# A change to a kernel

A Trainium2 kernel in Tile for eight cores. Each change is traced through the code before it is run; then its result is given, and at the end why.

## The inputs

From the reference program:

~~~python
kernel_name = 'mk_prb_d1_jaxref_r8_56cd9b'
~~~

The reference program's inputs, by name, type and shape, before any split over the cores:

~~~text
L0_attn_query: bfloat16 [16, 512, 128]
L0_attn_W_qkv: bfloat16 [384, 128]
L0_attn_b_qkv: bfloat16 [384]
L0_attn_W_out: bfloat16 [128, 128]
L0_attn_b_out: bfloat16 [128]
L0_attn_quantum_weights: bfloat16 [4, 8, 8]
L0_attn_photonic_phases: bfloat16 [16, 128]
L0_attn_entanglement_gates: bfloat16 [3, 8, 4]
L0_attn_superposition_logits: bfloat16 [4]
L0_ffn_Wg: bfloat16 [128, 8]
L0_ffn_W1: bfloat16 [8, 128, 512]
L0_ffn_b1: bfloat16 [8, 512]
L0_ffn_W2: bfloat16 [8, 512, 128]
L0_ffn_b2: bfloat16 [8, 128]
~~~

## The kernel

This version passes the check below. Parts that the changes do not touch are left out, as marked.

~~~python
import math
import concourse.bass as bass
import concourse.tile as tile
from concourse import mybir
from concourse.libnrt import PhysicalAddress, get_dma_mask_from_physical, logical_to_physical_core_id
from concourse.masks import make_identity
F32 = mybir.dt.float32
BF16 = mybir.dt.bfloat16
U16 = mybir.dt.uint16
I32 = mybir.dt.int32
AF = mybir.ActivationFunctionType
OP = mybir.AluOpType
AX = mybir.AxisListType
PI = math.pi
def input_shard_spec():
    return {"L0_attn_query": (("core_a", "core_b", "hbm"), None, None)}
def kernel(tc: tile.TileContext, ins: dict, outs: list) -> None:
    nc = tc.nc
    v, s, g, t, sy = nc.vector, nc.scalar, nc.gpsimd, nc.tensor, nc.sync
    ins = {k: h[:] for k, h in ins.items()}
    x = ins["L0_attn_query"].flatten_outer_dims()
    out = outs[0][:].flatten_outer_dims()
    with (
        tc.tile_pool(name="con", bufs=1) as con,
        tc.tile_pool(name="wk", bufs=2) as wk,
        tc.tile_pool(name="hp", bufs=2, space=bass.MemoryType.PSUM) as hp,
        tc.tile_pool(name="fp", bufs=2, space=bass.MemoryType.PSUM) as fp,
        tc.tile_pool(name="ap", bufs=4, space=bass.MemoryType.PSUM) as ap,
    ):
        def C(shape, dt, name, tag=None):
            return con.tile(shape, dt, name=name, tag=tag or name)
        idf = C([128, 128], F32, "idf")
        make_identity(nc, idf[:])
        idb = C([128, 128], BF16, "idb")
# ... lines 35 to 54 left out
        b1 = C([8, 512], BF16, "b1")
        sy.dma_start(out=b1[:], in_=ins["L0_ffn_b1"])
        b2 = C([64, 128], BF16, "b2")
        b2i = ins["L0_ffn_b2"]
        sy.dma_start(out=b2[:], in_=bass.AP(b2i.tensor, b2i.offset, [[128, 8], [0, 8], [1, 128]]))
        sl = C([128, 4], BF16, "sl")
        sy.dma_start(out=sl[:], in_=ins["L0_attn_superposition_logits"].partition_broadcast(128))
        wout = C([128, 128], BF16, "wout")
        sy.dma_start(out=wout[:], in_=ins["L0_attn_W_out"])
        bo = C([1, 128], BF16, "bo")
        sy.dma_start(out=bo[:], in_=ins["L0_attn_b_out"].unsqueeze(0))
        w1 = C([128, 8, 512], BF16, "w1")
        w1d = ins["L0_ffn_W1"].rearrange("e c h -> c e h")
        w2 = C([128, 8, 4, 128], BF16, "w2")
        w2d = ins["L0_ffn_W2"].rearrange("e (p b) c -> p e b c", b=4)
        for e in range(0, 8, 2):
            sy.dma_start(out=w1[:, e:e + 2, :], in_=w1d[:, e:e + 2, :])
# ... lines 72 to 77 left out
        v.memset(eps[:], 1e-5)
        ones = C([1, 128], BF16, "ones")
        g.memset(ones[:], 1.0)
        qbd = C([128, 2, 4, 8, 128], BF16, "qbd")
        mg = C([128, 4], F32, "mg")
        v.tensor_reduce(out=mg[:], in_=idf[:].rearrange("p (a g d) -> p g a d", a=2, g=4), axis=AX.XY, op=OP.add)
        mq = C([128, 8], F32, "mq")
        v.tensor_reduce(out=mq[:], in_=idf[:].rearrange("p (h q j) -> p q h j", h=2, q=8), axis=AX.XY, op=OP.add)
        md = C([128, 8], F32, "md")
        v.tensor_reduce(out=md[:], in_=idf[:].rearrange("p (q d) -> p q d", q=8), axis=AX.X, op=OP.add)
        def rsqrt(dst, a, n, its=2):
            yy = wk.tile([128, n], F32, name="yy", tag="yy%d" % n, bufs=1)
            v.tensor_scalar(dst.bitcast(I32), a.bitcast(I32), 1, None, OP.logical_shift_right)
            v.tensor_scalar(dst.bitcast(I32), dst.bitcast(I32), -1.0, 1597463007.0, OP.mult, OP.add)
            for _ in range(its):
                v.tensor_tensor(yy[:], dst, dst, OP.mult)
                v.scalar_tensor_tensor(yy[:], yy[:], -0.5, a, OP.mult, OP.mult)
                v.scalar_tensor_tensor(dst, yy[:], 1.5, dst, OP.add, OP.mult)
# ... lines 96 to 107 left out
        xn = C([128, 8, 128], F32, "xn")
# ... lines 109 to 113 left out
        wqkT = C([128, 256], BF16, "wqkT")
        wvT = C([128, 128], F32, "wvT")
        wps = ap.tile([128, 3, 128], BF16, name="wps", tag="a")
# ... lines 117 to 122 left out
        b1p = hp.tile([128, 4, 8], BF16, name="b1p", tag="h")
# ... lines 124 to 133 left out
        xg16 = xT16[:].rearrange("c (p g) -> c g p", g=8)
        for hh in range(2):
            xp = ap.tile([128, 4, 128], F32, name="xp", tag="a")
# ... lines 137 to 164 left out
        MG = 12582912.0
# ... lines 166 to 168 left out
        PIF = 3.1415925
        v.tensor_scalar(ang[:], ang[:], PIF, -PIF, OP.min, OP.max)
        T = C([128, 91], F32, "T")
        with tc.issue_after(xci.ins):
            sin = s.activation(T[:], ang[:], AF.Sin)
        lam = C([128, 2, 3, 7], F32, "lam")
        v.tensor_scalar(lam[:].rearrange("p a b c -> p (a b c)"), T[:, 44:86], math.sqrt(2.0), -1.0, OP.mult, OP.add)
        le0 = C([128, 2, 7], F32, "le0")
        v.tensor_tensor(le0[:], lam[:, :, 0, :], T[:, 0:14].rearrange("p (c i) -> p c i", c=2), OP.mult)
        Td = T[:, 20:44].rearrange("p (k c h) -> p k c h", k=2, c=2)
        nsd = C([128, 2, 6], F32, "nsd")
        v.tensor_scalar_mul(nsd[:], Td[:, :, 1, :], -1.0)
        kap = C([128, 4], F32, "kap")
        v.tensor_tensor(kap[:], T[:, 87:91], T[:, 87:91], OP.mult)
        v.tensor_scalar(kap[:], kap[:], -0.0225, 0.0625, OP.mult, OP.add)
        dr = C([128, 47, 128], BF16, "dr", "D9")
        dg = dr[:, 0:20]
        for h in range(6):
            for j, col in enumerate((Td[:, 0, 0, h:h + 1], Td[:, 0, 1, h:h + 1], nsd[:, 0, h:h + 1])):
                g.tensor_scalar(dg[:, j * 6 + h, :], idb[:], col, 1.0, OP.mult, OP.mult)
        for c in range(2):
            g.tensor_scalar(dg[:, 18 + c, :], idb[:], T[:, 14 + c:15 + c], 1.0, OP.mult, OP.mult)
        P2 = C([128, 2, 64], BF16, "P2")
        for c in range(2):
            v.tensor_tensor(P2[:, c], idb[:, 0:64], idb[:, 64:128], OP.add)
        cf = C([128, 27, 2], F32, "cf")
        v.tensor_copy(cf[:, 0:6, :].rearrange("p h c -> p c h"), Td[:, 1])
        v.tensor_copy(cf[:, 6:12, 0], nsd[:, 1])
        v.tensor_copy(cf[:, 6:12, 1], Td[:, 1, 0])
        v.tensor_copy(cf[:, 12:14, :], T[:, 16:20].rearrange("p (k c) -> p k c", c=2))
        for m in (0, 6):
            v.tensor_tensor(cf[:, 14 + m:20 + m, :].rearrange("p h c -> p c h"), cf[:, m:m + 6, :].rearrange("p h c -> p c h"),
                            lam[:, :, 2, 0:6], OP.mult)
        v.tensor_tensor(cf[:, 26, :], cf[:, 12, :], lam[:, :, 2, 6], OP.mult)
        rt = dr[:, 20:47]
        rt4 = rt.rearrange("p m (c x) -> p m c x", c=2)
        for eng, m0, m1 in ((v, 14, 27), (g, 0, 14)):
            eng.tensor_tensor(rt4[:, m0:m1], P2[:].unsqueeze(1).to_broadcast([128, m1 - m0, 2, 64]),
                              cf[:, m0:m1, :].unsqueeze(3).to_broadcast([128, m1 - m0, 2, 64]), OP.mult)
        swp = C([128, 128], BF16, "swp")
        v.tensor_copy(swp[:, 0:64], idb[:, 64:128])
        v.tensor_scalar_mul(swp[:, 64:128], idb[:, 0:64], -1.0)
        qk16 = C([128, 16, 8, 16], BF16, "qk16", "Q4")
        sq = C([128, 8, 256], F32, "sq", "S16")
        ss = C([128, 8, 16], F32, "ss")
        nr = C([128, 8, 16], F32, "nr")
        pjs = []
        for pr in range(4):
            pj = ap.tile([128, 2, 256], F32, name="pj", tag="a")
            pjs.append(pj)
            t.matmul(pj[:], ones[:], bq[:, 0:256].unsqueeze(1).to_broadcast([1, 2, 256]), start=True, stop=False)
            for bb in range(2):
                t.matmul(pj[:, bb, :], xg16[:, pr * 2 + bb], wqkT[:], start=False, stop=(bb == 1))
            s.activation(sq[:, pr * 2:pr * 2 + 2, :], pj[:], AF.Square)
            ssr = v.tensor_reduce(out=ss[:, pr * 2:pr * 2 + 2, :],
                            in_=sq[:, pr * 2:pr * 2 + 2, :].rearrange("p b (h d) -> p b h d", d=16), axis=AX.X, op=OP.add)
        tmp = C([128, 8, 1024], BF16, "tmp")
        gate, last = [sin], [sin]
        def experts():
            def second(n, e, hT):
                fo = fp.tile([128, 512], F32, name="fo", tag="f")
                for hb in range(4):
                    t.matmul(fo[:], w2[:, e, hb, :], hT[:, hb, :], start=(hb == 0), stop=(hb == 3))
                v.tensor_tensor(tmp[:, e, n * 512:n * 512 + 512], fo[:], cwB[:, e, n * 512:n * 512 + 512], OP.mult)
            prev = None
            for n in range(2):
                for e in range(8):
                    w1r = w1[:, e, :].rearrange("c (p b) -> c b p", b=4)
                    hT = wk.tile([128, 4, 512], BF16, name="hT", bufs=3)
                    with tc.issue_after(gate[0].ins):
                        for hb in range(4):
                            hps = hp.tile([128, 512], F32, name="hps", tag="h")
                            t.matmul(hps[:], w1r[:, hb, :], xT16[:, n * 512:n * 512 + 512], start=True, stop=True)
                            last[0] = s.activation(hT[:, hb, :], hps[:], AF.Gelu, bias=b1t[:, hb, e:e + 1])
                    if prev:
                        second(*prev)
                    prev = (n, e, hT)
                    yield
            second(*prev)
        ffn = experts()
        def pump(n=1):
            for _ in range(n):
                next(ffn, None)
        pump()
        gps = fp.tile([128, 8, 8], F32, name="gps", tag="f")
        for q in range(8):
            t.matmul(gps[:, q, :], xT32[:, q * 128:q * 128 + 128], wg[:], start=True, stop=True)
        vn = C([128, 8, 128], F32, "vn")
        sqv = C([128, 8, 128], F32, "sqv")
        ssv = C([128, 8, 8], F32, "ssv")
        nrv = C([128, 8, 8], F32, "nrv")
        for hh in range(2):
            pv = fp.tile([128, 4, 128], F32, name="pv", tag="f")
            t.matmul(pv[:], ones[:], bq[:, 256:384].unsqueeze(1).to_broadcast([1, 4, 128]), start=True, stop=False)
            for b in range(4):
                t.matmul(pv[:, b, :], xg32[:, hh * 4 + b], wvT[:], start=False, stop=(b == 3))
            s.copy(vn[:, hh * 4:hh * 4 + 4, :], pv[:])
            s.activation(sqv[:, hh * 4:hh * 4 + 4, :], pv[:], AF.Square)
        ssf = ss[:].rearrange("p a b -> p (a b)")
        v.tensor_scalar_max(ssf, ssf, 1e-24)
        rsqrt(nr[:].rearrange("p a b -> p (a b)"), ssf, 128)
        for pr in range(4):
            qkm = v.tensor_tensor(qk16[:, :, pr * 2:pr * 2 + 2, :].rearrange("p h b d -> p b h d"),
                            pjs[pr][:].rearrange("p b (h d) -> p b h d", d=16),
                            nr[:, pr * 2:pr * 2 + 2, :].unsqueeze(3).to_broadcast([128, 2, 16, 16]), OP.mult)
        with tc.issue_after(qkm.ins):
            gs = C([128, 8, 8], F32, "gs")
            v.tensor_copy(gs[:], gps[:])
            m1 = C([128, 8], F32, "m1")
            m2 = C([128, 8], F32, "m2")
            v.tensor_reduce(out=m1[:], in_=gs[:], axis=AX.X, op=OP.max)
            eq = C([128, 8, 8], F32, "eq")
            v.tensor_tensor(eq[:], gs[:], m1[:].unsqueeze(2).to_broadcast([128, 8, 8]), OP.is_equal)
            v.scalar_tensor_tensor(gs[:], eq[:], -1e30, gs[:], OP.mult, OP.add)
            v.tensor_reduce(out=m2[:], in_=gs[:], axis=AX.X, op=OP.max)
            eq2 = C([128, 8, 8], F32, "eq2")
            v.tensor_tensor(eq2[:], gs[:], m2[:].unsqueeze(2).to_broadcast([128, 8, 8]), OP.is_equal)
            v.tensor_tensor(m1[:], m1[:], m2[:], OP.subtract)
            s.activation(m1[:], m1[:], AF.Tanh, scale=0.5)
# ... lines 288 to 290 left out
            cwq = cw[:].rearrange("p e q -> p q e")
            v.tensor_tensor(eq[:], eq[:], m1[:].unsqueeze(2).to_broadcast([128, 8, 8]), OP.mult)
            v.tensor_tensor(eq2[:], eq2[:], m2[:].unsqueeze(2).to_broadcast([128, 8, 8]), OP.mult)
            cwi = v.tensor_tensor(cwq, eq[:], eq2[:], OP.add)
            cwp = fp.tile([64, 128], F32, name="cwp", tag="f")
            t.transpose(cwp[:], cw[:].rearrange("p e q -> p (e q)"), idf[:])
            cwT = C([64, 128], BF16, "cwT")
            s.copy(cwT[:], cwp[:])
            cwd = tc.dram_tile([64, 128], BF16, name="cwd")
            sy.dma_start(out=cwd[:, :], in_=cwT[:])
            cwB = C([128, 8, 1024], BF16, "cwB", "S16")
            for e in range(0, 8, 2):
                sy.dma_start(out=cwB[:, e:e + 2].rearrange("p e m -> p (e m)"),
                             in_=cwd[e * 8:e * 8 + 16, :].rearrange("a b -> (a b)").partition_broadcast(128))
        with tc.issue_after(cwi.ins):
            for hh in range(2):
                v.tensor_reduce(out=ssv[:, hh * 4:hh * 4 + 4, :],
                                in_=sqv[:, hh * 4:hh * 4 + 4, :].rearrange("p b (h d) -> p b h d", d=16), axis=AX.X, op=OP.add)
            ssvf = ssv[:].rearrange("p a b -> p (a b)")
            v.tensor_scalar_max(ssvf, ssvf, 1e-24)
            rsqrt(nrv[:].rearrange("p a b -> p (a b)"), ssvf, 64)
        X = C([128, 8, 2, 128], BF16, "X", "xn")
        X2 = C([128, 7, 256], BF16, "X2")
        for hh in range(2):
            xp2 = ap.tile([128, 4, 2, 128], BF16, name="xp2", tag="a")
            for h4 in range(4):
                h = hh * 4 + h4
                for w in range(2):
                    t.transpose(xp2[:, h4, w, :], qk16[:, w * 8 + h].rearrange("p g d -> p (g d)"), idb[:])
            v.tensor_copy(X[:, hh * 4:hh * 4 + 4], xp2[:])
            n = 4 - hh
            s.activation(X2[:, hh * 4:hh * 4 + n, :], xp2[:, 0:n].rearrange("p a b c -> p a (b c)"), AF.Square)
        pump(2)
        Y3 = C([128, 3, 2, 8, 128], BF16, "Y3")
        Xf = X[:].rearrange("p h w q -> p h (w q)")
        groups = ((0, 4), (4, 7))
        def group_tiles(name, n):
            return [wk.tile([128, n, h1 - h0, 256], BF16, name="%s%d" % (name, gi), bufs=1) for gi, (h0, h1) in enumerate(groups)]
        F = group_tiles("F", 2)
        Y = wk.tile([128, 2, 7, 256], BF16, name="Y")
        for gi, (h0, h1) in enumerate(groups):
            for c in range(2):
                for i in range(h0, h1):
                    fi = (v, g)[c].tensor_scalar(F[gi][:, c, i - h0, :], X2[:, i, :], le0[:, c, i:i + 1],
                                            T[:, c * 7 + i:c * 7 + i + 1], OP.mult, OP.add)
            for c in range(2):
                v.tensor_tensor(Y[:, c, h0:h1], F[gi][:, c], Xf[:, h0 + 1:h1 + 1, :], OP.mult)
        sg = C([128, 8, 16], F32, "sg")
        vs = C([128, 8, 8, 16], BF16, "vs")
        for k in range(2):
            S2 = group_tiles("S2", 2)
            F = group_tiles("F", 2)
            ct = group_tiles("ct", 1)
            for gi, h0, h1 in ((0, 0, 2), (0, 2, 4), (1, 4, 7)):
                o = gi * 4
                s.activation(S2[gi][:, :, h0 - o:h1 - o, :].rearrange("p c h n -> p c (h n)"),
                             Y[:, :, h0:h1, :].rearrange("p c h n -> p c (h n)"), AF.Square)
                cth = ct[gi][:, 0, h0 - o:h1 - o]
                v.tensor_tensor(cth, S2[gi][:, 0, h0 - o:h1 - o], S2[gi][:, 1, h0 - o:h1 - o], OP.add)
                if k == 1:
                    n = min(h1, 6) - h0
                    for c in range(2):
                        v.tensor_tensor(F[gi][:, c, h0 - o:h0 - o + n], cth[:, 0:n], Y[:, c, h0 + 1:h0 + n + 1, :], OP.mult)
                    if h1 == 7:
                        v.tensor_tensor(F[gi][:, 0, 2, :], cth[:, 2], Xf[:, 7, :], OP.mult)
                else:
                    for c in range(2):
                        for i in range(h0, h1):
                            fi = (v, g)[c].tensor_scalar(F[gi][:, c, i - o, :], ct[gi][:, 0, i - o, :],
                                                         lam[:, c, 1, i:i + 1], 1.0, OP.mult, OP.add)
            Yn = wk.tile([128, 2, 7, 256], BF16, name="Y") if k == 0 else None
            pump()
            if k == 0:
                for h in range(7):
                    z = ap.tile([128, 2, 256], F32, name="z", tag="a")
                    for b in range(2):
                        if h == 6:
                            t.matmul(z[:, b, :], dg[:, 18 + b, :], Xf[:, 7, :], start=True, stop=True)
                        else:
                            t.matmul(z[:, b, :], dg[:, b * 6 + h, :], Y[:, 0, h + 1, :], start=True, stop=False)
                            t.matmul(z[:, b, :], dg[:, (12, 0)[b] + h, :], Y[:, 1, h + 1, :], start=False, stop=True)
                    v.tensor_tensor(Yn[:, :, h, :], F[h // 4][:, :, h % 4, :], z[:], OP.mult)
            else:
                for h0, gh in [(h0, gh) for h0 in (0, 2, 4, 6) for gh in range(2)]:
                    lo = slice(gh * 64, gh * 64 + 64)
                    gi, o = h0 // 4, h0 % 4
                    z = ap.tile([128, 2, 2, 128], F32, name="z", tag="a")
                    for i in range(2):
                        h = h0 + i
                        if h == 7:
                            mm = [(13, Xf[lo, 7, :])]
                        elif h == 6:
                            mm = [(12, Xf[lo, 7, :]), (26, F[gi][lo, 0, 2, :])]
                        else:
                            mm = [(c * 6 + h, Y[lo, c, h + 1, :]) for c in range(2)]
                            mm += [(14 + c * 6 + h, F[gi][lo, c, o + i, :]) for c in range(2)]
                        for j, (m, rhs) in enumerate(mm):
                            zl = t.matmul(z[:, i].rearrange("p w q -> p (w q)"), rt[lo, m, :], rhs, start=(j == 0), stop=(j == len(mm) - 1))
                    (s.copy, v.tensor_copy)[gh](Y3[:, 0:2, gh, h0:h0 + 2, :].rearrange("p w h q -> p h w q"), z[:])
                    if o == 2:
                        hs = slice(h0 - 2, h0 + 2)
                        kp = ap.tile([128, 512], F32, name="kp", tag="a")
                        t.matmul(kp[:], swp[:], Y3[:, 1, gh, hs, :], start=True, stop=True)
                        s.copy(Y3[:, 2, gh, hs, :], kp[:].rearrange("p (h q) -> p h q", h=4))
                        if gh == 1:
                            for g4 in (3, 0, 1, 2):
                                if g4 == 3:
                                    g.tensor_scalar(qbd[:, :, g4, hs], Y3[:, 0, :, hs, :], mg[:, g4:g4 + 1], 1.0, OP.mult, OP.mult)
                                else:
                                    v.tensor_scalar(qbd[:, :, g4, hs], Y3[:, 0, :, hs, :], mg[:, g4:g4 + 1], None, OP.mult)
            Y = Yn
            with tc.issue_after(fi.ins):
                for hh in range(2):
                    b4 = slice(hh * 4, hh * 4 + 4)
                    if k == 0:
                        g.tensor_tensor(vn[:, b4].rearrange("p b (h d) -> p b h d", d=16),
                                        vn[:, b4].rearrange("p b (h d) -> p b h d", d=16),
                                        nrv[:, b4].unsqueeze(3).to_broadcast([128, 4, 8, 16]), OP.mult)
                        v.tensor_reduce(out=sg[:, b4], in_=vn[:, b4].rearrange("p b (h d) -> p b d h", d=16), axis=AX.X, op=OP.add)
                        v.tensor_scalar(sg[:, b4], sg[:, b4], 0.0, 2.0, OP.is_ge, OP.mult)
                        v.tensor_scalar_add(sg[:, b4], sg[:, b4], -1.0)
                    else:
                        g.tensor_tensor(vs[:, :, b4].rearrange("p h g d -> p g h d"),
                                        vn[:, b4].rearrange("p g (h d) -> p g h d", d=16),
                                        sg[:, b4].unsqueeze(2).to_broadcast([128, 4, 8, 16]), OP.mult)
            pump()
        with tc.issue_after(zl.ins):
            VL = C([128, 8, 2, 8, 8], BF16, "VL")
            vp = ap.tile([128, 8, 128], BF16, name="vp", tag="a")
            for h in range(8):
                t.transpose(vp[:, h, :], vs[:, h].rearrange("p g d -> p (g d)"), idb[:])
            vpr = vp[:].rearrange("p j (q x hf) -> p hf x q j", q=8, hf=2)
            for hf in range(2):
                s.copy(VL[:, :, hf], vpr[:, hf])
        wor = C([128, 8, 128], BF16, "wor")
        wor8 = C([128, 8, 8, 16], BF16, "wor8")
        v.tensor_copy(wor8[:], wout[:].rearrange("o (i d) -> o i d", d=16).unsqueeze(2).to_broadcast([128, 8, 8, 16]))
        for hh in range(2):
            wops = ap.tile([128, 4, 128], F32, name="wops", tag="a")
            for i4 in range(4):
                i = hh * 4 + i4
                t.matmul(wops[:, i4, :], wor8[:, i].rearrange("o q d -> o (q d)"), idb[:], start=True, stop=True)
            v.tensor_scalar(wor[:, hh * 4:hh * 4 + 4], wops[:], T[:, 86:87], None, OP.mult)
        slm = C([128, 1], F32, "slm")
        v.tensor_reduce(out=slm[:], in_=sl[:], axis=AX.X, op=OP.max)
        sup = C([128, 4], F32, "sup")
        v.tensor_scalar(sup[:], sl[:], slm[:], None, OP.subtract)
# ... lines 438 to 441 left out
        def soft(sb, after):
            sqs = sqss[sb]
            A = wk.tile([128, 32, 8], F32, name="A", bufs=2)
            sqv = sqs[:].rearrange("p g a b c -> p (g a) b c")
            v.tensor_tensor(A[:], sqv[:, :, 0, :], sqv[:, :, 1, :], OP.add)
            mx = wk.tile([128, 32], F32, name="mx", bufs=2)
            v.tensor_reduce(out=mx[:], in_=A[:], axis=AX.X, op=OP.max)
            v.tensor_tensor(A[:], A[:], mx[:].unsqueeze(2).to_broadcast([128, 32, 8]), OP.subtract)
            E_ = wk.tile([128, 4, 32, 8], F32, name="E_", tag="Y")
            Z = wk.tile([128, 128], F32, name="Z", bufs=2)
            with tc.issue_after(after.ins):
                for c in range(4):
                    ei = s.activation(E_[:, c], A[:], AF.Exp, scale=kap[:, c:c + 1])
            Ev = E_[:].rearrange("p c n j -> p (c n) j")
            v.tensor_reduce(out=Z[:], in_=Ev, axis=AX.X, op=OP.add)
            v.reciprocal(Z[:], Z[:])
            evi = v.tensor_tensor(Ev, Ev, Z[:].unsqueeze(2).to_broadcast([128, 128, 8]), OP.mult)
            if sb == 0:
                with tc.issue_after(ei.ins):
                    ei = s.activation(sup[:], sup[:], AF.Exp)
                    with tc.issue_after(evi.ins):
                        v.tensor_reduce(out=sm[:], in_=sup[:], axis=AX.X, op=OP.add)
                        v.reciprocal(sm[:], sm[:])
                        v.tensor_scalar(sup[:], sup[:], sm[:], None, OP.mult)
                        v.tensor_scalar_mul(e6[:], sup[:], 1e-6)
            return Ev, ei
        def root(Ev, after):
            w16 = wk.tile([128, 4, 2, 128], BF16, name="w16", bufs=2)
            with tc.issue_after(after.ins):
                r = s.activation(w16[:].rearrange("p a b c -> p (a b c)"), Ev.rearrange("p a b -> p (a b)"), AF.Sqrt, bias=e12[:])
            w16s.append(w16)
            return r
        sqss, w16s = [], []
        for sb in range(2):
            sqs = C([128, 2, 16, 2, 8], F32, "sqs%d" % sb, ("X2", "sqv")[sb])
            sqss.append(sqs)
            sps = [ap.tile([128, 16, 16], F32, name="sp%d" % gh, tag="a") for gh in range(2)]
            for col in range(16):
                if sb == 0 and col % 8 == 4:
                    pump()
                if sb == 1 and col == 4:
                    pump()
                hf, q = col // 8, col % 8
                for gh in range(2):
                    for tt in range(4):
                        p = q * 16 + sb * 8 + tt * 2 + hf
                        sl_ = t.matmul(sps[gh][tt * 32:tt * 32 + 32, col, :], qbd[:, gh, :, :, p].rearrange("p a b -> p (a b)"),
                                       Y3[:, 1:3, gh, :, p], start=True, stop=True)
            for gh in range(2):
                sqa = s.activation(sqs[:, gh].rearrange("p a b c -> p (a b c)"), sps[gh][:].rearrange("p a b -> p (a b)"), AF.Square)
            if sb == 0:
                Ev0, gate[0] = soft(0, sqa)
            else:
                r0 = root(Ev0, last[0])
                Ev1, ei = soft(1, r0)
                gate[0] = root(Ev1, ei)
            if sb == 0:
                with tc.issue_after(sl_.ins):
                    VT = C([128, 8, 128], BF16, "VT", "Q4")
                    vp2 = ap.tile([128, 8, 128], BF16, name="vp2", tag="a")
                    for k in range(8):
                        t.transpose(vp2[:, k, :], VL[:, k].rearrange("p a b c -> p (a b c)"), idb[:])
                    v.tensor_copy(VT[:], vp2[:])
                    Vb = C([128, 64, 8, 16], BF16, "Vb")
                    for q in range(8):
                        g.tensor_scalar(Vb[:, :, q, :], VT[:].rearrange("p a (b d) -> p (a b) d", d=16), mq[:, q:q + 1], 1.0,
                                        OP.mult, OP.mult)
        wob = C([128, 8, 8, 128], BF16, "wob", "qbd")
        for q in range(8):
            g.tensor_scalar(wob[:, :, q, :], wor[:], md[:, q:q + 1], 1.0, OP.mult, OP.mult)
        b2x = C([64, 8, 128], BF16, "b2x")
        for q in range(8):
            g.tensor_scalar(b2x[:, q], b2[:], mk[:, q:q + 1], 1.0, OP.mult, OP.mult)
        am = C([128, 4, 2, 512], BF16, "am", "D9")
        for sb in range(2):
            w16 = w16s[sb]
            wT = C([128, 4, 2, 128], BF16, "wT%d" % sb, ("xn", "vn")[sb])
            wp = ap.tile([128, 4, 2, 128], BF16, name="wp", tag="a")
            for c in range(4):
                for gh in range(2):
                    t.transpose(wp[:, c, gh, :], w16[:, c, gh, :], idb[:])
                v.tensor_scalar(wT[:, c], wp[:, c], sup[:, c:c + 1], None, OP.mult)
            Wb = wk.tile([128, 4, 4, 2, 64], BF16, name="Wb", tag=("F0", "S20")[sb], bufs=1)
            for th in range(2):
                wvs = [ap.tile([128, 4, 2, 8, 8], F32, name="wv%d" % hf, tag="a") for hf in range(2)]
                for t2 in range(2):
                    for gg in range(8):
                        for hf in range(2):
                            lo = hf * 64
                            tt = th * 2 + t2
                            o = tt * 32 + (gg % 4) * 8
                            t.matmul(wvs[hf][:, :, t2, gg, :],
                                     Vb[lo:lo + 64, (sb * 4 + tt) * 8 + gg].rearrange("p a b -> p (a b)"),
                                     wT[lo:lo + 64, :, gg // 4, o:o + 8], start=True, stop=True)
# ... lines 536 to 552 left out
        with tc.collective(replica_groups=[list(range(8))], shared_outs=[e_[:] for e_ in ev], sems=2) as cc:
            yps = [ap.tile([128, 4, 128], F32, name="yp", tag="a") for n in range(2)]
            def add(n, es):
                for e in es:
                    for q4 in range(4):
                        m = (n * 4 + q4) * 128
                        t.matmul(yps[n][:, q4, :], tmp[:, e, m:m + 128], idb[:], start=False, stop=False)
# ... lines 560 to 586 left out
~~~

## The check

Each version is built for the chip and then run in the instruction-level simulator with its race detector on. The run must end, and the outputs must be finite and agree with the reference within bounds. A version can fail by a data race, a semaphore race, a deadlock, NaN or inf, wrong values, a read of memory that it has not written, or a refusal by the build. The simulator fills memory that was never written with NaN and refuses most reads of bytes that still belong to an earlier tile. Tile gives a tile its slot at its first write; tiles of one tag take their slots in the order in which the code first writes them, while other ready work may be reordered; a deadlock over slots is found when the kernel is built.

## Change 1, to the kernel above

~~~diff
--- before.py
+++ after.py
@@ -78,7 +78,6 @@
         v.memset(eps[:], 1e-5)
         ones = C([1, 128], BF16, "ones")
         g.memset(ones[:], 1.0)
-        qbd = C([128, 2, 4, 8, 128], BF16, "qbd")
         mg = C([128, 4], F32, "mg")
         v.tensor_reduce(out=mg[:], in_=idf[:].rearrange("p (a g d) -> p g a d", a=2, g=4), axis=AX.XY, op=OP.add)
         mq = C([128, 8], F32, "mq")
@@ -181,13 +180,19 @@
         kap = C([128, 4], F32, "kap")
         v.tensor_tensor(kap[:], T[:, 87:91], T[:, 87:91], OP.mult)
         v.tensor_scalar(kap[:], kap[:], -0.0225, 0.0625, OP.mult, OP.add)
-        dr = C([128, 47, 128], BF16, "dr", "D9")
-        dg = dr[:, 0:20]
+        lc = C([128, 4, 6], F32, "lc")
+        for j, (c, co) in enumerate(((0, Td[:, 0, 0]), (1, Td[:, 0, 1]), (0, nsd[:, 0]), (1, Td[:, 0, 0]))):
+            v.tensor_tensor(lc[:, j], co, lam[:, c, 1, 0:6], OP.mult)
+        l7 = C([128, 2], F32, "l7")
+        v.tensor_tensor(l7[:], lam[:, :, 1, 6], T[:, 14:16], OP.mult)
+        dg = C([128, 46, 128], BF16, "dg", "qbd")
         for h in range(6):
-            for j, col in enumerate((Td[:, 0, 0, h:h + 1], Td[:, 0, 1, h:h + 1], nsd[:, 0, h:h + 1])):
+            cols = [Td[:, 0, 0, h:h + 1], Td[:, 0, 1, h:h + 1], nsd[:, 0, h:h + 1]] + [lc[:, j, h:h + 1] for j in range(4)]
+            for j, col in enumerate(cols):
                 g.tensor_scalar(dg[:, j * 6 + h, :], idb[:], col, 1.0, OP.mult, OP.mult)
         for c in range(2):
-            g.tensor_scalar(dg[:, 18 + c, :], idb[:], T[:, 14 + c:15 + c], 1.0, OP.mult, OP.mult)
+            g.tensor_scalar(dg[:, 42 + c, :], idb[:], T[:, 14 + c:15 + c], 1.0, OP.mult, OP.mult)
+            g.tensor_scalar(dg[:, 44 + c, :], idb[:], l7[:, c:c + 1], 1.0, OP.mult, OP.mult)
         P2 = C([128, 2, 64], BF16, "P2")
         for c in range(2):
             v.tensor_tensor(P2[:, c], idb[:, 0:64], idb[:, 64:128], OP.add)
@@ -200,8 +205,8 @@
             v.tensor_tensor(cf[:, 14 + m:20 + m, :].rearrange("p h c -> p c h"), cf[:, m:m + 6, :].rearrange("p h c -> p c h"),
                             lam[:, :, 2, 0:6], OP.mult)
         v.tensor_tensor(cf[:, 26, :], cf[:, 12, :], lam[:, :, 2, 6], OP.mult)
-        rt = dr[:, 20:47]
-        rt4 = rt.rearrange("p m (c x) -> p m c x", c=2)
+        rt = C([128, 27, 128], BF16, "rt", "D9")
+        rt4 = rt[:].rearrange("p m (c x) -> p m c x", c=2)
         for eng, m0, m1 in ((v, 14, 27), (g, 0, 14)):
             eng.tensor_tensor(rt4[:, m0:m1], P2[:].unsqueeze(1).to_broadcast([128, m1 - m0, 2, 64]),
                               cf[:, m0:m1, :].unsqueeze(3).to_broadcast([128, m1 - m0, 2, 64]), OP.mult)
@@ -218,12 +223,12 @@
             pjs.append(pj)
             t.matmul(pj[:], ones[:], bq[:, 0:256].unsqueeze(1).to_broadcast([1, 2, 256]), start=True, stop=False)
             for bb in range(2):
-                t.matmul(pj[:, bb, :], xg16[:, pr * 2 + bb], wqkT[:], start=False, stop=(bb == 1))
+                ssm = t.matmul(pj[:, bb, :], xg16[:, pr * 2 + bb], wqkT[:], start=False, stop=(bb == 1))
             s.activation(sq[:, pr * 2:pr * 2 + 2, :], pj[:], AF.Square)
             ssr = v.tensor_reduce(out=ss[:, pr * 2:pr * 2 + 2, :],
                             in_=sq[:, pr * 2:pr * 2 + 2, :].rearrange("p b (h d) -> p b h d", d=16), axis=AX.X, op=OP.add)
         tmp = C([128, 8, 1024], BF16, "tmp")
-        gate, last = [sin], [sin]
+        gate, last, pe_gate = [sin], [sin], [ssm]
         def experts():
             def second(n, e, hT):
                 fo = fp.tile([128, 512], F32, name="fo", tag="f")
@@ -235,7 +240,7 @@
                 for e in range(8):
                     w1r = w1[:, e, :].rearrange("c (p b) -> c b p", b=4)
                     hT = wk.tile([128, 4, 512], BF16, name="hT", bufs=3)
-                    with tc.issue_after(gate[0].ins):
+                    with tc.issue_after(gate[0].ins), tc.issue_after(pe_gate[0].ins):
                         for hb in range(4):
                             hps = hp.tile([128, 512], F32, name="hps", tag="h")
                             t.matmul(hps[:], w1r[:, hb, :], xT16[:, n * 512:n * 512 + 512], start=True, stop=True)
@@ -257,13 +262,14 @@
         sqv = C([128, 8, 128], F32, "sqv")
         ssv = C([128, 8, 8], F32, "ssv")
         nrv = C([128, 8, 8], F32, "nrv")
-        for hh in range(2):
+        def project_v(hh):
             pv = fp.tile([128, 4, 128], F32, name="pv", tag="f")
             t.matmul(pv[:], ones[:], bq[:, 256:384].unsqueeze(1).to_broadcast([1, 4, 128]), start=True, stop=False)
             for b in range(4):
                 t.matmul(pv[:, b, :], xg32[:, hh * 4 + b], wvT[:], start=False, stop=(b == 3))
             s.copy(vn[:, hh * 4:hh * 4 + 4, :], pv[:])
             s.activation(sqv[:, hh * 4:hh * 4 + 4, :], pv[:], AF.Square)
+        project_v(0)
         ssf = ss[:].rearrange("p a b -> p (a b)")
         v.tensor_scalar_max(ssf, ssf, 1e-24)
         rsqrt(nr[:].rearrange("p a b -> p (a b)"), ssf, 128)
@@ -271,7 +277,19 @@
             qkm = v.tensor_tensor(qk16[:, :, pr * 2:pr * 2 + 2, :].rearrange("p h b d -> p b h d"),
                             pjs[pr][:].rearrange("p b (h d) -> p b h d", d=16),
                             nr[:, pr * 2:pr * 2 + 2, :].unsqueeze(3).to_broadcast([128, 2, 16, 16]), OP.mult)
-        with tc.issue_after(qkm.ins):
+        X = C([128, 8, 2, 128], BF16, "X", "xn")
+        X2 = C([128, 7, 256], BF16, "X2")
+        for hh in range(2):
+            xp2 = ap.tile([128, 4, 2, 128], BF16, name="xp2", tag="a")
+            for h4 in range(4):
+                h = hh * 4 + h4
+                for w in range(2):
+                    xpi = t.transpose(xp2[:, h4, w, :], qk16[:, w * 8 + h].rearrange("p g d -> p (g d)"), idb[:])
+            xi = v.tensor_copy(X[:, hh * 4:hh * 4 + 4], xp2[:])
+            n = 4 - hh
+            x2i = s.activation(X2[:, hh * 4:hh * 4 + n, :], xp2[:, 0:n].rearrange("p a b c -> p a (b c)"), AF.Square)
+        gate[0], pe_gate[0] = x2i, xpi
+        with tc.issue_after(xi.ins):
             gs = C([128, 8, 8], F32, "gs")
             v.tensor_copy(gs[:], gps[:])
             m1 = C([128, 8], F32, "m1")
@@ -302,24 +320,8 @@
             for e in range(0, 8, 2):
                 sy.dma_start(out=cwB[:, e:e + 2].rearrange("p e m -> p (e m)"),
                              in_=cwd[e * 8:e * 8 + 16, :].rearrange("a b -> (a b)").partition_broadcast(128))
-        with tc.issue_after(cwi.ins):
-            for hh in range(2):
-                v.tensor_reduce(out=ssv[:, hh * 4:hh * 4 + 4, :],
-                                in_=sqv[:, hh * 4:hh * 4 + 4, :].rearrange("p b (h d) -> p b h d", d=16), axis=AX.X, op=OP.add)
-            ssvf = ssv[:].rearrange("p a b -> p (a b)")
-            v.tensor_scalar_max(ssvf, ssvf, 1e-24)
-            rsqrt(nrv[:].rearrange("p a b -> p (a b)"), ssvf, 64)
-        X = C([128, 8, 2, 128], BF16, "X", "xn")
-        X2 = C([128, 7, 256], BF16, "X2")
-        for hh in range(2):
-            xp2 = ap.tile([128, 4, 2, 128], BF16, name="xp2", tag="a")
-            for h4 in range(4):
-                h = hh * 4 + h4
-                for w in range(2):
-                    t.transpose(xp2[:, h4, w, :], qk16[:, w * 8 + h].rearrange("p g d -> p (g d)"), idb[:])
-            v.tensor_copy(X[:, hh * 4:hh * 4 + 4], xp2[:])
-            n = 4 - hh
-            s.activation(X2[:, hh * 4:hh * 4 + n, :], xp2[:, 0:n].rearrange("p a b c -> p a (b c)"), AF.Square)
+        with tc.issue_after(xpi.ins), tc.issue_after(x2i.ins):
+            project_v(1)
         pump(2)
         Y3 = C([128, 3, 2, 8, 128], BF16, "Y3")
         Xf = X[:].rearrange("p h w q -> p h (w q)")
@@ -334,7 +336,14 @@
                     fi = (v, g)[c].tensor_scalar(F[gi][:, c, i - h0, :], X2[:, i, :], le0[:, c, i:i + 1],
                                             T[:, c * 7 + i:c * 7 + i + 1], OP.mult, OP.add)
             for c in range(2):
-                v.tensor_tensor(Y[:, c, h0:h1], F[gi][:, c], Xf[:, h0 + 1:h1 + 1, :], OP.mult)
+                y0i = v.tensor_tensor(Y[:, c, h0:h1], F[gi][:, c], Xf[:, h0 + 1:h1 + 1, :], OP.mult)
+        with tc.issue_after(y0i.ins):
+            for hh in range(2):
+                v.tensor_reduce(out=ssv[:, hh * 4:hh * 4 + 4, :],
+                                in_=sqv[:, hh * 4:hh * 4 + 4, :].rearrange("p b (h d) -> p b h d", d=16), axis=AX.X, op=OP.add)
+            ssvf = ssv[:].rearrange("p a b -> p (a b)")
+            v.tensor_scalar_max(ssvf, ssvf, 1e-24)
+            rsqrt(nrv[:].rearrange("p a b -> p (a b)"), ssvf, 64)
         sg = C([128, 8, 16], F32, "sg")
         vs = C([128, 8, 8, 16], BF16, "vs")
         for k in range(2):
@@ -347,30 +356,46 @@
                              Y[:, :, h0:h1, :].rearrange("p c h n -> p c (h n)"), AF.Square)
                 cth = ct[gi][:, 0, h0 - o:h1 - o]
                 v.tensor_tensor(cth, S2[gi][:, 0, h0 - o:h1 - o], S2[gi][:, 1, h0 - o:h1 - o], OP.add)
-                if k == 1:
-                    n = min(h1, 6) - h0
-                    for c in range(2):
-                        v.tensor_tensor(F[gi][:, c, h0 - o:h0 - o + n], cth[:, 0:n], Y[:, c, h0 + 1:h0 + n + 1, :], OP.mult)
-                    if h1 == 7:
-                        v.tensor_tensor(F[gi][:, 0, 2, :], cth[:, 2], Xf[:, 7, :], OP.mult)
-                else:
-                    for c in range(2):
-                        for i in range(h0, h1):
-                            fi = (v, g)[c].tensor_scalar(F[gi][:, c, i - o, :], ct[gi][:, 0, i - o, :],
-                                                         lam[:, c, 1, i:i + 1], 1.0, OP.mult, OP.add)
+                n = min(h1, 6) - h0
+                for c in range(2):
+                    v.tensor_tensor(F[gi][:, c, h0 - o:h0 - o + n], cth[:, 0:n], Y[:, c, h0 + 1:h0 + n + 1, :], OP.mult)
+                if h1 == 7:
+                    v.tensor_tensor(F[gi][:, 0, 2, :], cth[:, 2], Xf[:, 7, :], OP.mult)
             Yn = wk.tile([128, 2, 7, 256], BF16, name="Y") if k == 0 else None
             pump()
             if k == 0:
                 for h in range(7):
                     z = ap.tile([128, 2, 256], F32, name="z", tag="a")
-                    for b in range(2):
+                    for c in range(2):
                         if h == 6:
-                            t.matmul(z[:, b, :], dg[:, 18 + b, :], Xf[:, 7, :], start=True, stop=True)
+                            mm = [(42 + c, Xf[:, 7, :]), (44 + c, F[1][:, 0, 2, :])]
                         else:
-                            t.matmul(z[:, b, :], dg[:, b * 6 + h, :], Y[:, 0, h + 1, :], start=True, stop=False)
-                            t.matmul(z[:, b, :], dg[:, (12, 0)[b] + h, :], Y[:, 1, h + 1, :], start=False, stop=True)
-                    v.tensor_tensor(Yn[:, :, h, :], F[h // 4][:, :, h % 4, :], z[:], OP.mult)
+                            Fh = F[h // 4][:, :, h % 4, :]
+                            mm = [(c * 6 + h, Y[:, 0, h + 1, :]), ((12, 0)[c] + h, Y[:, 1, h + 1, :]),
+                                  (18 + c * 6 + h, Fh[:, 0]), (30 + c * 6 + h, Fh[:, 1])]
+                        for j, (m, rhs) in enumerate(mm):
+                            t.matmul(z[:, c, :], dg[:, m, :], rhs, start=(j == 0), stop=(j == len(mm) - 1))
+                    (v.tensor_copy, s.copy)[h % 2](Yn[:, :, h, :], z[:])
+                qbd = C([128, 2, 4, 8, 128], BF16, "qbd")
             else:
+                def transpose_v():
+                    VL = C([128, 8, 2, 8, 8], BF16, "VL")
+                    vp = ap.tile([128, 8, 128], BF16, name="vp", tag="a")
+                    for h in range(8):
+                        t.transpose(vp[:, h, :], vs[:, h].rearrange("p g d -> p (g d)"), idb[:])
+                    vpr = vp[:].rearrange("p j (q x hf) -> p hf x q j", q=8, hf=2)
+                    for hf in range(2):
+                        s.copy(VL[:, :, hf], vpr[:, hf])
+                    VT = C([128, 8, 128], BF16, "VT", "Q4")
+                    vp2 = ap.tile([128, 8, 128], BF16, name="vp2", tag="a")
+                    for k in range(8):
+                        t.transpose(vp2[:, k, :], VL[:, k].rearrange("p a b c -> p (a b c)"), idb[:])
+                    v.tensor_copy(VT[:], vp2[:])
+                    Vb = C([128, 64, 8, 16], BF16, "Vb")
+                    for q in range(8):
+                        g.tensor_scalar(Vb[:, :, q, :], VT[:].rearrange("p a (b d) -> p (a b) d", d=16), mq[:, q:q + 1], 1.0,
+                                        OP.mult, OP.mult)
+                    return Vb
                 for h0, gh in [(h0, gh) for h0 in (0, 2, 4, 6) for gh in range(2)]:
                     lo = slice(gh * 64, gh * 64 + 64)
                     gi, o = h0 // 4, h0 % 4
@@ -387,6 +412,8 @@
                         for j, (m, rhs) in enumerate(mm):
                             zl = t.matmul(z[:, i].rearrange("p w q -> p (w q)"), rt[lo, m, :], rhs, start=(j == 0), stop=(j == len(mm) - 1))
                     (s.copy, v.tensor_copy)[gh](Y3[:, 0:2, gh, h0:h0 + 2, :].rearrange("p w h q -> p h w q"), z[:])
+                    if h0 == 4 and gh == 1:
+                        Vb = transpose_v()
                     if o == 2:
                         hs = slice(h0 - 2, h0 + 2)
                         kp = ap.tile([128, 512], F32, name="kp", tag="a")
@@ -394,34 +421,25 @@
                         s.copy(Y3[:, 2, gh, hs, :], kp[:].rearrange("p (h q) -> p h q", h=4))
                         if gh == 1:
                             for g4 in (3, 0, 1, 2):
-                                if g4 == 3:
+                                if g4 == 3 and h0 == 2:
                                     g.tensor_scalar(qbd[:, :, g4, hs], Y3[:, 0, :, hs, :], mg[:, g4:g4 + 1], 1.0, OP.mult, OP.mult)
                                 else:
                                     v.tensor_scalar(qbd[:, :, g4, hs], Y3[:, 0, :, hs, :], mg[:, g4:g4 + 1], None, OP.mult)
             Y = Yn
-            with tc.issue_after(fi.ins):
+            if k == 0:
                 for hh in range(2):
                     b4 = slice(hh * 4, hh * 4 + 4)
-                    if k == 0:
+                    with tc.issue_after(fi.ins):
                         g.tensor_tensor(vn[:, b4].rearrange("p b (h d) -> p b h d", d=16),
                                         vn[:, b4].rearrange("p b (h d) -> p b h d", d=16),
                                         nrv[:, b4].unsqueeze(3).to_broadcast([128, 4, 8, 16]), OP.mult)
-                        v.tensor_reduce(out=sg[:, b4], in_=vn[:, b4].rearrange("p b (h d) -> p b d h", d=16), axis=AX.X, op=OP.add)
-                        v.tensor_scalar(sg[:, b4], sg[:, b4], 0.0, 2.0, OP.is_ge, OP.mult)
-                        v.tensor_scalar_add(sg[:, b4], sg[:, b4], -1.0)
-                    else:
-                        g.tensor_tensor(vs[:, :, b4].rearrange("p h g d -> p g h d"),
-                                        vn[:, b4].rearrange("p g (h d) -> p g h d", d=16),
-                                        sg[:, b4].unsqueeze(2).to_broadcast([128, 4, 8, 16]), OP.mult)
+                    v.tensor_reduce(out=sg[:, b4], in_=vn[:, b4].rearrange("p b (h d) -> p b d h", d=16), axis=AX.X, op=OP.add)
+                    v.tensor_scalar(sg[:, b4], sg[:, b4], 0.0, 2.0, OP.is_ge, OP.mult)
+                    v.tensor_scalar_add(sg[:, b4], sg[:, b4], -1.0)
+                    g.tensor_tensor(vs[:, :, b4].rearrange("p h g d -> p g h d"),
+                                    vn[:, b4].rearrange("p g (h d) -> p g h d", d=16),
+                                    sg[:, b4].unsqueeze(2).to_broadcast([128, 4, 8, 16]), OP.mult)
             pump()
-        with tc.issue_after(zl.ins):
-            VL = C([128, 8, 2, 8, 8], BF16, "VL")
-            vp = ap.tile([128, 8, 128], BF16, name="vp", tag="a")
-            for h in range(8):
-                t.transpose(vp[:, h, :], vs[:, h].rearrange("p g d -> p (g d)"), idb[:])
-            vpr = vp[:].rearrange("p j (q x hf) -> p hf x q j", q=8, hf=2)
-            for hf in range(2):
-                s.copy(VL[:, :, hf], vpr[:, hf])
         wor = C([128, 8, 128], BF16, "wor")
         wor8 = C([128, 8, 8, 16], BF16, "wor8")
         v.tensor_copy(wor8[:], wout[:].rearrange("o (i d) -> o i d", d=16).unsqueeze(2).to_broadcast([128, 8, 8, 16]))
@@ -477,9 +495,7 @@
             sqss.append(sqs)
             sps = [ap.tile([128, 16, 16], F32, name="sp%d" % gh, tag="a") for gh in range(2)]
             for col in range(16):
-                if sb == 0 and col % 8 == 4:
-                    pump()
-                if sb == 1 and col == 4:
+                if col == 0:
                     pump()
                 hf, q = col // 8, col % 8
                 for gh in range(2):
@@ -489,23 +505,10 @@
                                        Y3[:, 1:3, gh, :, p], start=True, stop=True)
             for gh in range(2):
                 sqa = s.activation(sqs[:, gh].rearrange("p a b c -> p (a b c)"), sps[gh][:].rearrange("p a b -> p (a b)"), AF.Square)
-            if sb == 0:
-                Ev0, gate[0] = soft(0, sqa)
-            else:
-                r0 = root(Ev0, last[0])
-                Ev1, ei = soft(1, r0)
-                gate[0] = root(Ev1, ei)
-            if sb == 0:
-                with tc.issue_after(sl_.ins):
-                    VT = C([128, 8, 128], BF16, "VT", "Q4")
-                    vp2 = ap.tile([128, 8, 128], BF16, name="vp2", tag="a")
-                    for k in range(8):
-                        t.transpose(vp2[:, k, :], VL[:, k].rearrange("p a b c -> p (a b c)"), idb[:])
-                    v.tensor_copy(VT[:], vp2[:])
-                    Vb = C([128, 64, 8, 16], BF16, "Vb")
-                    for q in range(8):
-                        g.tensor_scalar(Vb[:, :, q, :], VT[:].rearrange("p a (b d) -> p (a b) d", d=16), mq[:, q:q + 1], 1.0,
-                                        OP.mult, OP.mult)
+        Ev0, ei = soft(0, sqa)
+        Ev1, ei = soft(1, ei)
+        r0 = root(Ev0, ei)
+        gate[0] = root(Ev1, r0)
         wob = C([128, 8, 8, 128], BF16, "wob", "qbd")
         for q in range(8):
             g.tensor_scalar(wob[:, :, q, :], wor[:], md[:, q:q + 1], 1.0, OP.mult, OP.mult)
~~~

### Trace

1. The hunks in order.
 - `qbd` loses its early declaration.
 - `dr` (47 blocks, tag "D9") is split into `dg` [128,46,128] under tag "qbd" and `rt` [128,27,128] under "D9". New coefficient tiles `lc` and `l7` appear.
 - `ssm` names the last `pj` matmul, and `pe_gate` adds a gate to the expert matmuls into `hps`.
 - `pv` becomes `project_v(hh)`: half 0 stays in place, half 1 moves behind the router.
 - `X`/`X2` (tags "xn", "X2") move ahead of the router, and the gates become `x2i`, `xpi`.
 - The `ssv`/`nrv` work moves behind `y0i`.
 - In k = 0, `F` becomes ct·Y, `z` gets four products, and `Yn` is copied out by VectorE and ScalarE in turn. `qbd` is declared there.
 - `transpose_v` moves `VL`, `VT`, `Vb` into k = 1. The `vs` product moves into k = 0.
 - Pumps, `soft` and `root` are reordered around the score loop.

2. Indices of `dg`. `cols` has 3 + 4 = 7 entries, written at `j * 6 + h`, so blocks 0 to 41. Then `42 + c` and `44 + c` give 42 to 45, 46 in all. Block 18+h is `lc[:,0]` = Td00·lam0, 24+h is `lc[:,1]` = Td01·lam1, 30+h is nsd·lam0, 36+h is Td00·lam1. The reader takes `(18 + c * 6 + h, Fh[:, 0])` and `(30 + c * 6 + h, Fh[:, 1])`, so c = 0 reads 18+h and 30+h, and c = 1 reads 24+h and 36+h. These agree.

3. Is the algebra the same? Before, Yn_c = (1 + lam_c·ct)·z_c, with z_0 = Td00·Y0 + nsd·Y1 and z_1 = Td01·Y0 + Td00·Y1. Now F_c = ct_h·Y_c(h+1), and the two extra products add lam_c·ct times the same sums. For h = 6, block 42+c times X7 plus `l7` = lam_c6·T[14+c] times F[1][:,0,2] = ct6·X7 gives the old factor. The rounding to bf16 moves from F to the `lc` blocks, a comparable size. Values match.

4. Is every read part of `F` written in k = 0? Trip (0,0,2): n = 2, F[0][:,c,0:2] from Y 1 and 2. Trip (0,2,4): n = 2, F[0][:,c,2:4] from Y 3 and 4. Trip (1,4,7): n = min(7,6) − 4 = 2, F[1][:,c,0:2] from Y 5 and 6, then F[1][:,0,2]. Only F[1][:,1,2] is unwritten, and h = 6 names component 0 only. The largest Y index read by the matmuls is h+1 = 6 of 7. No unwritten read.

5. New operand shapes. `Td[:, 0, 0]`, `nsd[:, 0]` and `lam[:, c, 1, 0:6]` are each [128,6]. `lam[:, :, 1, 6]` and `T[:, 14:16]` are [128,2]. All are fp32 in SBUF, and lam and nsd are written before. GpSimd reads `idb`, `lc`, `l7`, all SBUF. The Trainium skill's PSUM page bars GpSimd from PSUM; no moved GpSimd line (`vn`, `vs`, `Vb`) names a PSUM tile. Legal.

6. PSUM of the k = 0 `z`: [128,2,256] fp32 is 2048 bytes, one bank. Component 0 runs start through stop over four matmuls before component 1's `start=True`. That start clears the bank's has_written bits but, by the skill's PSUM page, not data. Component 0 has no matmul left to add, so its sum survives. For h = 6 the chain has two products with the same flags. Both copies wait for both chains through tile dependencies.

7. Tag "qbd": `dg`, `qbd`, `wob` in write order. `dg` is 46·256 = 11776 bytes inside the 16384-byte slot. Its last reads are the k = 0 matmuls; `qbd` is first written in k = 1 at h0 = 2, gh = 1, traced after them. Could a k = 0 matmul need `qbd`? None does, so no cycle. For g4 0..3 and hs 0:4, 4:8 the whole tile is written before the scores. `wob` still follows the scores.

8. Tag "D9": `rt` is 6912 bytes, `am` 8192, so the slot shrinks from 12032 to 8192. `lc` and `l7` hold 96 and 8 bytes. The visible con-pool change is a net saving, so no space suspicion. `rt[lo, m, :]` now indexes a tile instead of a slice, with the same m range 0 to 26.

9. Tag "f" has two slots. Write order: `gps`, `pv`0, `cwp`, `pv`1, `fo`. Could `cwp` or `pv`1 wait for ever? `pv`0 is freed by its ScalarE copy and square. `gps` is freed by `v.tensor_copy(gs[:], gps[:])`, which issues behind `xi`. `xi` needs `qk16`, from `pjs` and `nr`, none of it from the router. `pv`1 issues behind `xpi` and `x2i`, both complete without it. No cycle. `fo` first appears at `pump(2)`, after `cwB` is bound and traced.

10. The first pump gates on `ssm`. Four `pj` tiles fill the four "a" slots and are read again by the `qk16` product. The expert matmuls use "h" and "f" only, so they hold nothing `qkm` needs. `xp2` takes a slot after a `pj` is freed. The generator leaves both `issue_after` blocks before `yield`, so no gate leaks into later code.

11. Moved `X`: its slot "xn" needs all readers of `xn` finished. The printed code between the old and new position reads `xT32`, `xg32`, `qk16`, not `xn`. `X2` for hh = 1 takes n = 3, entries 4 to 6. `sqv` and `vn` get their second halves from `project_v(1)`, traced before the `ssv` reduction and the `vn` product. `nrv` is ready by its tile dependency. `fi` is still bound by the first F loop, whose last trip is c = 1, a GpSimd instruction.

12. `transpose_v` runs once, after the z copy of (4,1). `vs` was written for both halves in k = 0. `VT` takes "Q4", whose `qk16` was last read by the `xp2` transposes. The inner `for k` is local to the function, so the outer k stays 1. `vp`, `vp2` (2048 bytes each) pass through "a" among z and kp tiles that are all evacuated. `Vb` is returned and bound in the kernel's scope before the `Wb` loop reads it.

13. Scores and softmax: sb = 0 takes two "a" slots, sb = 1 two more, freed by the squares. `soft(0)` and `soft(1)` now both run before `root`. E_ uses tag "Y" with two slots: E_0 takes the first free Y, E_1 the other; both Y tiles are dead after k = 1. `root(Ev0)` then reads a slot nobody reclaims. A, mx, Z and w16 have bufs=2, enough for two live copies. `soft(0)` returns the `sup` Exp as `ei`, a ScalarE instruction, so `soft(1, ei)` gates forward only.

14. Pumps: the printed calls were 1 + 2 + 4 + 2 + 1 = 10; now 1 + 2 + 4 + 2 = 9. Full exhaustion takes 17 steps. Would the last `second(1, 7)` be missing, leaving `tmp[:, 7, 512:1024]` unwritten? The remaining pumps are in left-out lines (536 to 552 or 560 to 586), so whether they have slack is not shown. `next(ffn, None)` tolerates calls past the end, which fits a draining call but does not prove one. This stays open.

15. Forecast. The riskiest new accesses are the recycled `qbd` slot, closed by the k = 0 matmuls, which are traced before `qbd`'s first write and do not need it, and the F-based products, closed by the index check in steps 2 to 4. The only open point is the one fewer pump, which printed lines do not turn into a fault. A pass is expected.

Verdict before the run: it passes the check (chance of passing: 86 in 100).

### Result

The version passed the check.

## Why change 1 passed

A near version produced NaN or inf:

~~~text
concourse.bass_interp.WorkerFailure: Worker process crashed during simulation: 1 (exit code 1), 2 (exit code 1), 3 (exit code 1), 4 (exit code 1), 5 (exit code 1), 6 (exit code 1), 7 (exit code 1), 8 (exit code 1)
Worker 1 raised bass_rust.NonfiniteError: vp_802 has 65536 nan elements, 100%
(The other workers' errors are in this exception's `raised`, and on stderr.)
~~~

From that version to this one:

~~~diff
--- before.py
+++ after.py
@@ -427,18 +427,17 @@
                                     v.tensor_scalar(qbd[:, :, g4, hs], Y3[:, 0, :, hs, :], mg[:, g4:g4 + 1], None, OP.mult)
             Y = Yn
-            with tc.issue_after(fi.ins):
+            if k == 0:
                 for hh in range(2):
                     b4 = slice(hh * 4, hh * 4 + 4)
-                    if k == 0:
+                    with tc.issue_after(fi.ins):
                         g.tensor_tensor(vn[:, b4].rearrange("p b (h d) -> p b h d", d=16),
                                         vn[:, b4].rearrange("p b (h d) -> p b h d", d=16),
                                         nrv[:, b4].unsqueeze(3).to_broadcast([128, 4, 8, 16]), OP.mult)
-                        v.tensor_reduce(out=sg[:, b4], in_=vn[:, b4].rearrange("p b (h d) -> p b d h", d=16), axis=AX.X, op=OP.add)
-                        v.tensor_scalar(sg[:, b4], sg[:, b4], 0.0, 2.0, OP.is_ge, OP.mult)
-                        v.tensor_scalar_add(sg[:, b4], sg[:, b4], -1.0)
-                    else:
-                        g.tensor_tensor(vs[:, :, b4].rearrange("p h g d -> p g h d"),
-                                        vn[:, b4].rearrange("p g (h d) -> p g h d", d=16),
-                                        sg[:, b4].unsqueeze(2).to_broadcast([128, 4, 8, 16]), OP.mult)
+                    v.tensor_reduce(out=sg[:, b4], in_=vn[:, b4].rearrange("p b (h d) -> p b d h", d=16), axis=AX.X, op=OP.add)
+                    v.tensor_scalar(sg[:, b4], sg[:, b4], 0.0, 2.0, OP.is_ge, OP.mult)
+                    v.tensor_scalar_add(sg[:, b4], sg[:, b4], -1.0)
+                    g.tensor_tensor(vs[:, :, b4].rearrange("p h g d -> p g h d"),
+                                    vn[:, b4].rearrange("p g (h d) -> p g h d", d=16),
+                                    sg[:, b4].unsqueeze(2).to_broadcast([128, 4, 8, 16]), OP.mult)
             pump()
         wor = C([128, 8, 128], BF16, "wor")
~~~

The easiest place to break was `vs`. The change moves its reader into `transpose_v()`, which runs inside k = 1 at `if h0 == 4 and gh == 1:`, ahead of the block that stands after `Y = Yn`. The passing version computes `vs` in that later block under `if k == 0:`, for both values of `hh`, so all of `vs` is written one k-trip before `t.transpose(vp[:, h, :], vs[:, h]...` reads it.

In the near version the `vs` product is still the `else` arm, traced in k = 1 after the z loop. `transpose_v()` is then traced first and its eight transposes read a `vs` that nothing has written. Tile's dependencies follow the code's order, so no edge makes them wait for a later write. The message fits: `vp_802 has 65536 nan elements, 100%`, and `vp` is [128, 8, 128], with 128·8·64 = 65536 being half of its 131072. So the count is not the whole tile's element number; it is that of `vpr[:, hf]`, the half of `vp` that one `s.copy` reads (likely how it is counted).

The rule comes from the check: memory never written is NaN. Before the change the same `else` arm was safe, because `VL` and `vp` stood after the k loop.

On a chip. No chip run of this version is shown, and a pass in the simulator leaves that open.

The trace in hindsight. Step 12 decided it: "`vs` was written for both halves in k = 0" is the closing fact, though stated in one clause without the order of the k = 1 block against `transpose_v()`. Step 15 names `qbd` and the F products as riskiest; the near run shows `vs` was the sharper risk.

Step 13's "sb = 0 takes two "a" slots, sb = 1 two more, freed by the squares" holds: the count of four agrees with `bufs=4`. Step 3 is false in one clause, "The rounding to bf16 moves from F to the `lc` blocks": `F` is still a BF16 tile, so the product ct·Y is rounded there too, and the rounding of the `lc` blocks in `dg` comes on top of it. The pass shows that the outputs stayed within the bounds.

Step 14 rested on left-out lines; its counts of 10 and 9 recount correctly. The pass settles that no unwritten part of `tmp` reached the output in simulation.

To carry over. When a consumer is moved to an earlier point of an unrolled loop trip, check that the block writing its source is traced before that point, in an earlier trip if need be; Tile orders a read only after writes already traced.
